# A change to a kernel

A Trainium2 kernel in raw Bass. Each change is traced through the code before it is run; then its result is given, and at the end why.

## The inputs

From the reference program:

~~~python
kernel_name = 'mk_conv_preact_d2_conv_nchw384_r4_25cd39'
_drawn_inputs = setup_inputs
def setup_inputs(seed: int=0):
    np.random.seed(seed)
    _w = jnp.asarray
    def _rec_inputs():
        import jax
        import jax.numpy as jnp
        _gk = jax.random.key(seed)
        x = -0.0002221 + 1 * jax.random.normal(jax.random.fold_in(_gk, 1), (16, 96, 16, 16), jnp.float32)
        return x
    x = _rec_inputs()
    def _L0_conv_setup():
        import jax, jax.numpy as jnp
        import numpy as np
        from jax import lax
        NUM_HEADS = 8
        EPS = 1e-12
        def _l2norm(t):
            n = jnp.sqrt(jnp.sum(t * t, axis=-1, keepdims=True))
            return t / jnp.maximum(n, EPS)
        key = jax.random.key(seed)
        k1, k2, k3, k4 = jax.random.split(key, 4)
        b, c, h, w = (16, 96, 16, 16)
        x = jax.random.normal(k1, (b, c, h, w), dtype=jnp.float32)
        w_qkv = jax.random.normal(k2, (3 * c, c), dtype=jnp.float32) * (1.0 / np.sqrt(c))
        w_dw = jax.random.normal(k3, (3 * c, 1, 3, 3), dtype=jnp.float32) * (1.0 / 3.0)
        w_proj = jax.random.normal(k4, (c, c), dtype=jnp.float32) * (1.0 / np.sqrt(c))
        temperature = jnp.ones((1, NUM_HEADS, 1, 1), dtype=jnp.float32)
        return {'x': x, 'w_qkv': w_qkv, 'w_dw': w_dw, 'w_proj': w_proj, 'temperature': temperature}
    _L0_conv_all = _L0_conv_setup()
    _L0_conv_in = {k: v for k, v in _L0_conv_all.items() if k in ('w_qkv', 'w_dw', 'w_proj', 'temperature')}
    del _L0_conv_all
    def _L1_conv_setup():
        import jax, jax.numpy as jnp
        import numpy as np
        B, C, H, W = (32, 96, 28, 28)
        E, HID, K = (4, 96, 2)
        key = jax.random.key(seed)
        ks = jax.random.split(key, 5)
        x = jax.random.normal(ks[0], (B, C, H, W), jnp.float32)
        gate_w = jax.random.normal(ks[1], (C, E), jnp.float32) * 0.02
        gate_b = jnp.zeros((E,), jnp.float32)
        w1 = jax.random.normal(ks[2], (E, HID, C), jnp.float32) * 0.02
        b1 = jnp.zeros((E, HID), jnp.float32)
        w2 = jax.random.normal(ks[3], (E, C, HID), jnp.float32) * 0.02
        b2 = jnp.zeros((E, C), jnp.float32)
        return {'x': x, 'gate_w': gate_w, 'gate_b': gate_b, 'w1': w1, 'b1': b1, 'w2': w2, 'b2': b2}
    _L1_conv_all = _L1_conv_setup()
    _L1_conv_in = {k: v for k, v in _L1_conv_all.items() if k in ('gate_w', 'gate_b', 'w1', 'b1', 'w2', 'b2')}
    del _L1_conv_all
    return {'x': x, 'L0_conv_w_qkv': _L0_conv_in['w_qkv'], 'L0_conv_w_dw': _L0_conv_in['w_dw'], 'L0_conv_w_proj': _L0_conv_in['w_proj'], 'L0_conv_temperature': _L0_conv_in['temperature'], 'L1_conv_gate_w': _L1_conv_in['gate_w'], 'L1_conv_gate_b': _L1_conv_in['gate_b'], 'L1_conv_w1': _L1_conv_in['w1'], 'L1_conv_b1': _L1_conv_in['b1'], 'L1_conv_w2': _L1_conv_in['w2'], 'L1_conv_b2': _L1_conv_in['b2']}
def setup_inputs(seed=0):
    import zlib
    import numpy as np
    out = dict(_drawn_inputs(seed))
    spreads = {'L0_conv_temperature': (1.0, 0.6),
     'L1_conv_gate_b': (0.0, 0.8),
     'L1_conv_b1': (0.0, 0.335),
     'L1_conv_b2': (0.0, 0.1)}
    factors = {'L1_conv_gate_w': 8.0}
    for name, (base, spread) in spreads.items():
        noise = np.random.default_rng([zlib.crc32(name.encode()), seed]).standard_normal(out[name].shape)
        drawn = base * np.exp(spread * noise) if base else spread * noise
        out[name] = jnp.asarray(drawn.astype(out[name].dtype))
    for name, factor in factors.items():
        out[name] = (out[name] * factor).astype(out[name].dtype)
    return out
~~~

## The kernel

This version passes the check below. Parts that the changes do not touch are left out, as marked.

~~~python
from contextlib import ExitStack
import concourse.bass as bass
from concourse import mybir
ALU = mybir.AluOpType
ACT = mybir.ActivationFunctionType
AX = mybir.AxisListType
F32 = mybir.dt.float32
F16 = mybir.dt.float16
BF16 = mybir.dt.bfloat16
B, C, H, W = 16, 96, 16, 16
HW = H * W
PAIRS = B // 2
T = 2 * HW
TILES = T // 128
TAPS = 9
# ... lines 16 to 18 left out
EXPERTS = 4
ED = EXPERTS * C
MT = ED // 128
QK = 2 * C
GN_EPS = 1e-5
L2_EPS = 1e-12
# ... lines 25 to 32 stand in the diff
NT = PAIRS * TILES
CHUNKS = [(0, 4), (4, PAIRS)]
HT = PAIRS * MT
CHAIN_COLS = [(0, 2), (2, 6), (6, 10), (10, 16), (16, 20), (20, 24), (24, 26), (26, 30), (30, 32)]
TURN_CHAIN = {0: 1, 1: 2, 3: 3, 4: 4, 6: 5, 7: 6}
# ... lines 38 to 46 stand in the diff
    CONST_AT[_n] = (_at, _at + _w)
    _at += _w
CONST_W = _at
def build(nc, x, w_qkv, w_dw, w_proj, temperature, gate_w, gate_b, w1, b1, w2, b2, consts, out):
    ctx = ExitStack()
    with ctx:
        def sb(name, shape, dt=F32):
            return ctx.enter_context(nc.sbuf_tensor(name, shape, dt))
        def sem(name):
            return ctx.enter_context(nc.semaphore(name))
        cst = sb("cst", [128, CONST_W])
        def const(name, parts):
            a, b = CONST_AT[name]
            return cst[0:parts, a:b]
# ... lines 61 to 72 left out
        b2_sb = sb("b2_sb", [EXPERTS, C])
        ones = sb("ones", [128, 128])
# ... lines 75 to 99 left out
        w2T = sb("w2T", [128, MT, C])
        x_sb = sb("x_sb", [C, PAIRS, T])
# ... lines 102 to 135 left out
        hidden = sb("hidden", [128, PAIRS, MT, T])
# ... lines 137 to 145 left out
        tied = sb("tied", [128, NT, 16])
        beaten = sb("beaten", [128, NT, 16])
        rank = sb("rank", [128, NT, EXPERTS])
        chosen = sb("chosen", [128, 2, NT, EXPERTS])
        present = sb("present", [128, 3, 2, EXPERTS])
        top_all = sb("top_all", [128, 2, NT, EXPERTS])
        top = sb("top", [128, 2, NT])
# ... lines 153 to 181 stand in the diff
            return ctx.enter_context(nc.psum_tensor(name, [128, width], F32))
        qk_ps = [ps("qk_ps0"), ps("qk_ps1")]
        v_ps = ps("v_ps", 1024)
        sc_ps = ps("sc_ps")
        small_ps = ps("small_ps")
        out_ps = ps("out_ps")
# ... lines 188 to 194 stand in the diff
        MEAN, DEVI, VAR = 0, 32, 64
        SQ, RK = QK, QK + 4
        COUNT, BIAS = 0, 64
        def logit_ps(p, n=1):
            if p < 3:
                return small_ps[:, 96 + 16 * p:96 + 16 * (p + n)]
# ... lines 201 to 229 left out
        norm_done = sem("norm_done")
# ... lines 231 to 251 left out
        rk_taken = sem("rk_taken")
# ... lines 253 to 260 left out
        x1_done = sem("x1_done")
# ... lines 262 to 272 left out
        g_exp_ready = sem("g_exp_ready")
        top_diff_ready = sem("top_diff_ready")
# ... lines 275 to 290 stand in the diff
        stored = [sem(f"stored{p}") for p in range(2)]
        x_dram = x.rearrange("(i b) c h w -> i c b (h w)", b=2)
        out_dram = out.rearrange("(i b) c h w -> i c b (h w)", b=2)
        def wait(eng, s, value):
            if value > 0:
                eng.wait_ge(s, value)
        def chunk(c):
            return slice(CHUNKS[c][0] * TILES, CHUNKS[c][1] * TILES)
# ... lines 299 to 305 left out
        def v_window(dy, dx):
            at = (1 + dy) * VP + 2 + dx
# ... lines 308 to 310 left out
        def wait_hidden_taken(eng, h):
            if h in RELU_DVE:
                eng.wait_ge(hid_by_dve, by_dve(h))
            else:
                eng.wait_ge(hid_by_act, h + 1 - by_dve(h))
        def gate_beaten(eng, c):
            t = chunk(c)
            eng.wait_ge(compared, 3 * c + 1)
            eng.tensor_tensor(tied[:, t, :], ties[:, t, :],
                              const("tri", 128).unsqueeze(1).broadcast_to([128, t.stop - t.start, 16]), ALU.mult)\
               .then_inc(compared, 1)
            eng.wait_ge(compared, 3 * c + 2)
            eng.tensor_tensor(beaten[:, t, :], tied[:, t, :],
                              beats[:, t, :, :].rearrange("p t e j -> p t (e j)"), ALU.add).then_inc(compared, 1)
# ... lines 325 to 376 left out
        def _(eng):
            eng.dma_start(cst[:, :], consts).then_inc(in_c, 16)
            def copy_late():
# ... lines 380 to 382 left out
                for m in range(MT):
                    a = eng.activation(w2T[:, m, :], out_ps[:, C * (m + 1):C * (m + 2)], ACT.Copy,
                                       scale=w1_back[:, m:m + 1])
# ... lines 386 to 402 left out
            def square_dev(k):
                lo, hi = CHAIN_COLS[k]
                eng.wait_ge(mean_ready, k + 1)
                eng.activation(dev2[:, lo:hi], norm_ps[k][0:C, DEVI + lo:DEVI + hi], ACT.Square).then_inc(dev_ready, 1)
            def normalise(i):
# ... lines 408 to 410 left out
                for b in range(2):
                    a = eng.activation(xs[p][:, b * HW:(b + 1) * HW], x_sb[:, i, b * HW:(b + 1) * HW], ACT.Identity,
                                       scale=rstd[:, 2 * i + b:2 * i + b + 1], bias=shift[:, 2 * i + b:2 * i + b + 1])
# ... lines 414 to 425 left out
            def shift_low(i):
# ... lines 427 to 430 left out
                eng.copy(inner(x_lo[p], 2)[:, :, :, 0:W - 1], src[:, :, :, 1:W]).then_inc(lo_ready, 1)
            def heads_exp(a):
                eng.wait_ge(max_ready, a + 1)
                for b in range(2):
                    e = eng.activation(sc_exp[:, b, :], sc_qk[:, b, :], ACT.Exp, bias=neg_max[:, b:b + 1],
                                       accum_out=sc_sum[:, b:b + 1])
                e.then_inc(exp_ready, 1)
            def take_mix(a):
                eng.wait_ge(mix_done, a + 1)
                wait(eng, out_done, a)
                eng.copy(mix_sb[:, :, :], mix_ps[0:C, 0:QK].rearrange("p (b o) -> p b o", b=2)).then_inc(mix_ready, 1)
            def normalise2(i):
                at = 16 + 2 * i
                eng.wait_ge(norm_done, Y_CHAIN[i] + 1)
                wait(eng, gate_done, i - 3)
                wait(eng, xn2_lo_ready, i - 3)
                for b in range(2):
                    a = eng.activation(xn2[i % 4][:, b * HW:(b + 1) * HW], x_sb[:, i, b * HW:(b + 1) * HW],
                                       ACT.Identity, scale=rstd[:, at + b:at + b + 1], bias=shift[:, at + b:at + b + 1])
                a.then_inc(xn2_ready, 1)
            def high_xn2(i):
                eng.wait_ge(xn2_ready, i + 1)
                eng.copy(xn2_hi[:, i, :], xn2[i % 4][:, :]).then_inc(xn2_hi_ready, 1)
            def relu(h):
                m, n = h // MT, h % MT
                eng.wait_ge(hid_done, h + 1)
                eng.activation(hidden[:, m, n, :], hid_ps[h % 4], ACT.Relu, bias=b1_scaled[:, n:n + 1])\
                   .then_inc(hid_by_act, 1)
            def gate_exps(c):
                eng.wait_ge(g_in_ready, c + 1)
                eng.activation(g_exp[:, chunk(c), :], g_in[:, chunk(c), :], ACT.Exp).then_inc(g_exp_ready, 1)
            def top_exps(c):
                eng.wait_ge(top_diff_ready, c + 1)
                eng.activation(top_exp[:, chunk(c)], top_diff[:, chunk(c)], ACT.Exp).then_inc(top_exp_ready, 1)
            def take_u(n):
# ... lines 466 to 471 stand in the diff
            eng.copy(wv_hi[:, :], out_ps[0:C, 0:C]).then_inc(wv_set, 1)
            shift_high(0)
            high_weights(1)
            high_weights(2)
            for i in range(PAIRS):
# ... lines 477 to 491 left out
                if i >= 5:
                    normalise2(i - 5)
                    high_xn2(i - 5)
                if i == 0:
                    copy_late()
# ... lines 497 to 542 stand in the diff
            for p in range(2):
                for t in (x_a[p], x_lo[p]):
                    for row in (0, H + 1):
                        eng.memset(t[0:C, :, :, row, :], 0.0)
# ... lines 547 to 549 left out
            eng.memset(ones[:, :], 1.0).then_inc(ones_set, 1)
            def low_parts(i):
                p = i % 2
                eng.wait_ge(hi_mid, i + 1)
                wait(eng, tile_done, 4 * (i - 1))
                eng.tensor_tensor(inner(x_lo[p], 1), xs[p][:, :].rearrange("c (b h w) -> c b h w", b=2, w=W),
                                  inner(x_a[p], 1), ALU.subtract).then_inc(lo_mid, 1)
# ... lines 557 to 560 left out
            def sum_squares(a):
                sq = qk_sq[:, :, :].rearrange("p (b h) o -> p b h o", b=2)
                eng.wait_ge(qk_taken, 2 * a + 2)
                eng.tensor_tensor(sq_sum[:, :, :], sq[:, :, 0, :], sq[:, :, 1, :], ALU.add).then_inc(sq_ready, 1)
# ... lines 565 to 587 left out
            sum_squares(7)
            head_rnorm(7)
# ... lines 590 to 616 stand in the diff
                eng.wait_ge(prep, 5)
                for s in range(3):
                    to = sc_ps[0:C, s * C:(s + 1) * C] if s < 2 else out_ps[0:C, 0:C]
                    mm = eng.transpose(to, wqkv_scaled[:, s, :], const("ident", C)[:, 0:C])
                mm.then_inc(wT_ready, 1)
            def prepare_late():
                eng.wait_ge(w1_step, 5)
                eng.transpose(out_ps[0:C, 0:C], wproj_sb[:, :], const("ident", C)[:, 0:C])
                for m in range(MT):
                    eng.transpose(mix_ps[0:C, m * 128:(m + 1) * 128], w1_scaled[:, m, :], const("ident", 128))
                    mm = eng.transpose(out_ps[:, C * (m + 1):C * (m + 2)], w2_sb[:, m * 128:(m + 1) * 128],
                                       const("ident", C)[:, 0:C])
                mm.then_inc(late_T, 1)
            def conv_taps(i, n, first, last):
                p, b, half = i % 2, n // 2, n % 2
                if half == 0 and first == 0:
                    wait(eng, qk_taken, 2 * i + b - 1)
                to = qk_ps[b][:, half * QK:(half + 1) * QK]
                if i == 0 or i == 1 and n == 0:
# ... lines 636 to 638 left out
                    for t in range(first, last):
# ... lines 640 to 646 left out
                        mm = eng.matmul(to, lo, w_a[0:C, t, :], start=False, stop=(t == TAPS - 1),
                                        skip_group_check=True)
                else:
# ... lines 650 to 653 left out
                    for t in range(first, last):
                        dy, dx = t // 3, t % 3
                        eng.matmul(to, window(x_a[p][:, dx, b], half, dy), w_a[:, t, :], start=(t == 0), stop=False,
                                   skip_group_check=True)
                        mm = eng.matmul(to, window(x_b[p][:, dx, b], half, dy), w_b[:, t, :], start=False,
                                        stop=False, skip_group_check=True)
                        if dx == 2:
                            mm = eng.matmul(to, window(x_c[p][:, b], half, dy), w_c[:, dy, :], start=False,
# ... lines 662 to 664 left out
            def keep_warm(n, to=qk_ps[1]):
                for _ in range(n):
                    eng.matmul(to[:, 0:128], ones[:, :], ones[:, :], start=True, stop=True)
            def norm_means(k, gates):
# ... lines 669 to 680 left out
            def norm_vars(k):
                lo, hi = CHAIN_COLS[k]
                eng.wait_ge(vd_ready, k + 1)
                eng.matmul(norm_ps[k][0:C, VAR + lo:VAR + hi], const("avg", C), var_dev[:, lo:hi], start=True, stop=True)\
                   .then_inc(var_ready, 1)
            def project_v(i):
# ... lines 687 to 693 left out
                for b in range(2):
                    to = v_bank[b][0:C, VP:VP + VLEN].rearrange("c (h w) -> c h w", w=VP)[:, :, 2:VP]
                    for n, (wt, xt) in enumerate(((wv_hi, x_a), (wv_lo, x_a), (wv_hi, x_lo))):
                        mm = eng.matmul(to, wt[:, :], inner(xt[p], 1)[:, b], start=(n == 0), stop=(n == 2))
# ... lines 698 to 705 left out
            def norms(a):
# ... lines 707 to 709 left out
                for b in range(2):
                    for kind in range(2):
                        at = SQ + 2 * kind + b
                        mm = eng.matmul(sc_ps[0:C, at:at + 1], sq_sum[:, b, kind * C:(kind + 1) * C],
# ... lines 714 to 719 left out
            def mix_heads(a):
                eng.wait_ge(attn_ready, a + 1)
                if a == 0:
                    eng.wait_ge(late_set, 2)
                    eng.wait_ge(w1_lo_set, 1)
                if a == PAIRS - 1:
                    eng.wait_ge(logit_free, 4)
                for b in range(2):
                    mm = eng.matmul(mix_ps[0:C, b * C:(b + 1) * C], attn[:, b, :], wprojT[:, :], start=True, stop=True)
                mm.then_inc(mix_done, 1)
            def apply_mix(a):
                eng.wait_ge(mix_ready, a + 1)
                eng.wait_ge(tap_done, 8 * (a + 1))
                wait(eng, x1_done, a)
                for b in range(2):
                    mm = eng.matmul(out_ps[0:C, b * HW:(b + 1) * HW], mix_sb[:, b, :],
                                    v_acc[a % 3][:, b, :].rearrange("c (h w) -> c h w", w=VP)[:, :, 0:W],
                                    start=True, stop=True)
                mm.then_inc(out_done, 1)
            def gate(p, chains, mixes):
                eng.wait_ge(xn2_ready, p + 1)
                wait(eng, logit_free, min(p, 5))
                if p < 3:
                    eng.wait_ge(norm_done, chains)
                else:
                    eng.wait_ge(mix_ready, mixes)
                for t in range(TILES):
                    mm = eng.matmul(logit_ps(p)[:, 4 * t:4 * t + 4], xn2[p % 4][:, t * 128:(t + 1) * 128],
                                    gate_w_sb[:, :], start=True, stop=True)
                mm.then_inc(gate_done, 1)
            def first(h):
# ... lines 751 to 759 left out
                to = hid_ps[h % 4]
                eng.matmul(to, w1_hi[:, n, :], xn2_hi[:, m, :], start=True, stop=False)
                eng.matmul(to, w1_lo[:, n, :], xn2_hi[:, m, :], start=False, stop=False)
                eng.matmul(to, w1_hi[:, n, :], xn2_lo[:, m, :], start=False, stop=True).then_inc(hid_done, 1)
# ... lines 764 to 770 left out
            for i in range(PAIRS):
# ... lines 772 to 796 left out
                if i >= 5:
                    gate(i - 5, {5: 5, 6: 6, 7: 7}[i], 0)
# ... lines 799 to 869 stand in the diff
                    eng.wait_ge(logit_free, PAIRS)
                elif i == 1:
                    wait_hidden_taken(eng, HT - 1)
                else:
# ... lines 874 to 887 stand in the diff
                    t = slice(b * HW, (b + 1) * HW)
# ... lines 889 to 912 stand in the diff
            def prep_scales():
                eng.wait_ge(in_w, 32)
                eng.tensor_reduce(max_w[:, :], wqkv_sb[:, :, :], AX.X, ALU.max, apply_absolute_value=True)
                eng.tensor_reduce(max_dw[:, :], wdw_sb[:, :, :], AX.X, ALU.max, apply_absolute_value=True)\
                   .then_inc(prep, 1)
            def combine_scales():
# ... lines 919 to 925 left out
                eng.reciprocal(row_scale[:, :], row_max[:, :]).then_inc(prep, 1)
            def scale_weights():
                eng.wait_ge(prep, 4)
                eng.tensor_tensor(wqkv_scaled[:, :, :], wqkv_sb[:, :, :],
                                  row_scale[:, :].unsqueeze(2).broadcast_to([C, 3, C]), ALU.mult).then_inc(prep, 1)
                eng.tensor_scalar(v_taps[:, :], wdw_sb[:, 2, :], row_max[:, 2:3], 1.0 / X_SCALE,
                                  ALU.mult, ALU.mult).then_inc(prep, 1)
# ... lines 933 to 937 left out
            def low_weights(g):
                eng.wait_ge(wc_hi_set, g + 1)
                eng.tensor_tensor(w_b[0:C, 3 * g:3 * g + 3, :], wc[:, 3 * g:3 * g + 3, :],
                                  w_a[0:C, 3 * g:3 * g + 3, :], ALU.subtract).then_inc(wc_lo_set, 1)
            def prep_weights():
# ... lines 943 to 948 left out
                eng.tensor_tensor(wv_lo[:, :], out_ps[0:C, 0:C], wv_hi[:, :], ALU.subtract).then_inc(wv_set, 1)
# ... lines 950 to 956 left out
            def prep_w1():
# ... lines 958 to 962 left out
                eng.scalar_tensor_tensor(out=w1_top[:, :], in0=abs_b1[:, :], scalar=1.0 / 1024, in1=max_w1[:, :],
                                         op0=ALU.mult, op1=ALU.max).then_inc(w1_step, 1)
# ... lines 965 to 976 left out
            def low_w1():
                eng.wait_ge(late_set, 1)
                eng.tensor_tensor(w1_lo[:, :, :], mix_ps[0:C, 0:ED].rearrange("p (m d) -> p m d", m=MT),
                                  w1_hi[:, :, :], ALU.subtract).then_inc(w1_lo_set, 1)
            def prep_late():
# ... lines 982 to 985 left out
                eng.tensor_tensor(floors[:, :, :], floors[:, :, :], floors[:, :, :], ALU.mult).then_inc(floors_set, 1)
                eng.tensor_tensor(temp_own[:, :], temp_all[:, :],
                                  const("head", C).rearrange("p (h e) -> p h e", e=D)[:, :, 0], ALU.mult)\
                   .then_inc(temp_ready, 1)
                eng.wait_ge(temp_ready, 1)
                eng.tensor_reduce(temp_sb[:, :], temp_own[:, :], AX.X, ALU.add).then_inc(temp_ready, 1)
# ... lines 992 to 997 stand in the diff
                s.then_inc(stats_done, 1)
            def x_stats(i):
                eng.wait_ge(in_x[i], 16)
                image_stats(i, 2 * i)
            def x1_stats(i):
                eng.wait_ge(x1_done, i + 1)
# ... lines 1004 to 1009 left out
            def add_dev(k):
                lo, hi = CHAIN_COLS[k]
                eng.wait_ge(mv_ready, k + 1)
                eng.wait_ge(dev_ready, k + 1)
                eng.tensor_tensor(var_dev[:, lo:hi], mv[:, lo:hi, 1], dev2[:, lo:hi], ALU.add).then_inc(vd_ready, 1)
            def add_eps(k):
                lo, hi = CHAIN_COLS[k]
                eng.wait_ge(var_ready, k + 1)
                eng.tensor_scalar(var_eps[:, lo:hi], norm_ps[k][0:C, VAR + lo:VAR + hi], GN_EPS, X_SCALE ** -2,
                                  ALU.add, ALU.mult).then_inc(eps_ready, 1)
            def make_shift(k):
                lo, hi = CHAIN_COLS[k]
                eng.wait_ge(rstd_ready, k + 1)
                eng.scalar_tensor_tensor(out=shift[:, lo:hi], in0=norm_ps[k][0:C, MEAN + lo:MEAN + hi], scalar=-1.0,
                                         in1=rstd[:, lo:hi], op0=ALU.mult, op1=ALU.mult).then_inc(norm_done, 1)
            OUTER = [(dy, dx) for dy in (-1, 0, 1) for dx in (-1, 0, 1) if (dy, dx) != (0, 0)]
            def taps(i, lo, hi):
                if lo == 0:
                    eng.wait_ge(v_init, i + 1)
                for n in range(lo, hi):
                    dy, dx = OUTER[n]
                    t = 3 * (dy + 1) + dx + 1
                    wait(eng, tap_done, 8 * i + n)
# ... lines 1033 to 1067 left out
            def head_attn(a):
                eng.wait_ge(exp_ready, a + 1)
                eng.reciprocal(sc_rec[:, :], sc_sum[:, :]).then_inc(rec_set, 1)
                eng.wait_ge(rec_set, a + 1)
                wait(eng, mix_done, a)
                for b in range(2):
                    s = eng.scalar_tensor_tensor(out=attn[:, b, :].rearrange("p (h e) -> p h e", h=HEADS),
                                                 in0=sc_exp[:, b, :].unsqueeze(1).broadcast_to([C, HEADS, D]),
                                                 scalar=sc_rec[:, b:b + 1],
                                                 in1=const("head", C).rearrange("p (h e) -> p h e", h=HEADS),
                                                 op0=ALU.mult, op1=ALU.mult)
                s.then_inc(attn_ready, 1)
# ... lines 1080 to 1086 left out
            def relu(h):
                m, n = h // MT, h % MT
                eng.wait_ge(hid_done, h + 1)
                eng.tensor_scalar(hidden[:, m, n, :], hid_ps[h % 4], b1_scaled[:, n:n + 1], 0.0, ALU.add, ALU.max)\
                   .then_inc(hid_by_dve, 1)
            steps = [0]
            def step(ins):
                steps[0] += 1
                ins.then_inc(g_step, 1)
                eng.wait_ge(g_step, steps[0])
            def gate_logits(c):
# ... lines 1098 to 1101 left out
                eng.tensor_tensor(g_in[:, t, :], flat, g_max[:, t].unsqueeze(2).broadcast_to(list(flat.shape)),
                                  ALU.subtract).then_inc(g_in_ready, 1)
# ... lines 1104 to 1126 left out
            def gate_scores(c):
# ... lines 1128 to 1131 left out
                step(eng.tensor_tensor(g_prob[:, t, :], g_exp[:, t, :],
                                       g_rec[:, t].unsqueeze(2).broadcast_to([128, n, EXPERTS]), ALU.mult))
                step(eng.tensor_tensor(top_all[:, :, t, :], chosen[:, :, t, :],
                                       g_prob[:, t, :].unsqueeze(1).broadcast_to([128, 2, n, EXPERTS]), ALU.mult))
                step(eng.tensor_reduce(top[:, :, t], top_all[:, :, t, :], AX.X, ALU.add))
                eng.tensor_tensor(top_diff[:, t], top[:, 1, t], top[:, 0, t], ALU.subtract).then_inc(top_diff_ready, 1)
            def gate_weights(c):
# ... lines 1139 to 1160 stand in the diff
            prep_scales()
            add_dev(0)
            add_eps(0)
            combine_scales()
            make_shift(0)
# ... lines 1166 to 1183 left out
            for i in range(1, PAIRS):
# ... lines 1185 to 1193 left out
                if i in TURN_CHAIN:
                    add_eps(TURN_CHAIN[i])
                taps(i, 5, 6)
                head_factors(i - 1)
                taps(i, 6, 8)
                if i in TURN_CHAIN:
                    make_shift(TURN_CHAIN[i])
# ... lines 1201 to 1208 stand in the diff
                    head_attn(i - 1)
                if i == 1:
                    x_stats(5)
                if i == 2:
                    x_stats(6)
                    x_stats(7)
                if i + 1 in TURN_CHAIN:
# ... lines 1216 to 1221 stand in the diff
            head_max(7)
            add_mix(6)
            take_logits(3)
            head_attn(7)
# ... lines 1226 to 1244 stand in the diff
            gate_weights(0)
            take_logits(5, 3)
            gate_logits(1)
            gate_split(0)
            gate_compare(1)
# ... lines 1250 to 1299 stand in the diff
    t = {n: np.zeros((128, w), np.float32) for n, w in CONSTS}
    t["ident"][:] = np.eye(128)
    same = (c[:, None] // GROUP == c[None, :] // GROUP) / GROUP
    t["avg"][:C] = same
    t["dev"][:C] = np.eye(C) - same
    t["head"][:C] = c[:, None] // D == c[None, :] // D
# ... lines 1306 to 1315 stand in the diff
def kernel(**inputs):
    import numpy as np
# ... lines 1318 to 1321 left out
    named = [(n, np.ascontiguousarray(inputs[n])) for n in _INS] + [("consts", constants())]
# ... lines 1323 to 1329 left out
~~~

## The check

Each version is built for the chip and then run in the instruction-level simulator with its race detector on. The run must end, and the outputs must be finite and agree with the reference within bounds. A version can fail by a data race, a semaphore race, a deadlock, NaN or inf, wrong values, a read of memory that it has not written, or a refusal by the build. The simulator fills memory that was never written with NaN and refuses most reads of bytes that still belong to an earlier tile.

## Change 1, to the kernel above

~~~diff
--- before.py
+++ after.py
@@ -25,8 +25,7 @@
 X_SCALE = 16.0
 W_SCALE = 16.0
 TINY = 1e-20
-URANK = 6
-U = 2 * URANK
+U = 3
 VP = W + 2
 VLEN = H * VP
 PACKS = 6
@@ -38,9 +37,9 @@
 X_CHAIN = [0, 1, 1, 2, 2, 3, 3, 3]
 Y_CHAIN = [4, 4, 5, 5, 6, 7, 7, 8]
 STATS_BEFORE = [1, 3, 5, 9, 10, 12, 13, 15, 16]
-RELU_DVE = (2, 6, 16, 18)
+RELU_DVE = (2, 6, 18, 20, 22)
 CONSTS = [("ident", 128), ("avg", C), ("dev", C), ("head", C), ("slot", D), ("tri", 16),
-          ("sel", 2), ("part", 3)]
+          ("own", 12)]
 CONST_AT = {}
 _at = 0
 for _n, _w in CONSTS:
@@ -153,29 +152,17 @@
         top_diff = sb("top_diff", [128, NT])
         top_exp = sb("top_exp", [128, NT])
         top_den = sb("top_den", [128, NT])
-        top_w = sb("top_w", [128, 2, NT])
-        tw_hi = sb("tw_hi", [128, 2, NT], BF16)
-        tw_rest = sb("tw_rest", [128, 2, NT])
-        tw_mid = sb("tw_mid", [128, 2, NT], BF16)
-        tw_lo = sb("tw_lo", [128, 2, NT], BF16)
+        top_w = sb("top_w", [128, NT])
+        tw_rest = sb("tw_rest", [128, NT])
         u_tok = sb("u_tok", [128, NT, U], BF16)
         ident_bf = sb("ident_bf", [128, 128], BF16)
         u_sb = sb("u_sb", [U, B * HW], BF16)
-        on_rows = sb("on_rows", [U, 2 * EXPERTS])
-        on_cols = sb("on_cols", [EXPERTS, U])
-        spread0 = sb("spread0", [U, EXPERTS])
-        spread1 = sb("spread1", [U, EXPERTS])
-        spread = sb("spread", [U, ED], BF16)
-        bias_hi = sb("bias_hi", [U, C], BF16)
-        bias_rest = sb("bias_rest", [U, C])
-        bias_mid = sb("bias_mid", [U, C], BF16)
-        bias_lo = sb("bias_lo", [U, C], BF16)
-        bias32 = sb("bias32", [U, C])
-        bias_a = sb("bias_a", [U, C])
-        bias_b = sb("bias_b", [U, C])
-        bias_c = sb("bias_c", [U, C])
-        bias_d = sb("bias_d", [U, C])
-        bias_u = sb("bias_u", [U, C], BF16)
+        ones_bf = sb("ones_bf", [U, 128], BF16)
+        slope_e = sb("slope_e", [128, 2, EXPERTS])
+        slope_cols = sb("slope_cols", [EXPERTS, 2])
+        slope_own = sb("slope_own", [128, 2, MT, EXPERTS])
+        slope = sb("slope", [128, 2, MT])
+        bias_col = sb("bias_col", [C, 2])
         h_mixed = [sb(f"h_mixed{p}", [128, MT, T]) for p in range(2)]
         out_sb = xs
         def ps(name, width=512):
@@ -188,7 +175,7 @@
         mix_ps = ps("mix_ps")
         v_bank = [v_ps[:, 0:512], v_ps[:, 512:1024]]
         hid_ps = [qk_ps[0][:, :], qk_ps[1][:, :], v_bank[0], v_bank[1]]
-        coef_ps = hid_ps[0:3]
+        w0_ps = hid_ps[0:2]
         y_ps = [mix_ps[:, :], v_bank[1]]
         uT_bank = [sc_ps, out_ps, sc_ps, out_ps]
         norm_ps = [small_ps[:, 0:96]] * 8 + [sc_ps[:, 256:352]]
@@ -275,16 +262,17 @@
         top_exp_ready = sem("top_exp_ready")
         present_ready = sem("present_ready")
         count_done = sem("count_done")
-        on_cols_ready = sem("on_cols_ready")
-        spread_ready = sem("spread_ready")
+        cols_step = sem("cols_step")
+        slope_ready = sem("slope_ready")
         bias_done = sem("bias_done")
-        bias_copied = sem("bias_copied")
-        bias_step = sem("bias_step")
         bias_ready = sem("bias_ready")
         u_ready = sem("u_ready")
         uT_done = sem("uT_done")
         u_taken = sem("u_taken")
-        coef_done = sem("coef_done")
+        w0_done = sem("w0_done")
+        coef_set = sem("coef_set")
+        x1_biased = sem("x1_biased")
+        second_done = sem("second_done")
         mixed_done = sem("mixed_done")
         y_done = sem("y_done")
         y_taken = sem("y_taken")
@@ -466,6 +454,14 @@
                 eng.wait_ge(uT_done, n + 1)
                 eng.copy(u_sb[:, n * 1024:(n + 1) * 1024],
                          uT_bank[n][0:U, :].bitcast(BF16)[:, 0:1024]).then_inc(u_taken, 1)
+            def coefs(i):
+                eng.wait_ge(w0_done, i + 1)
+                if i == 0:
+                    eng.wait_ge(slope_ready, 1)
+                for m in range(MT):
+                    wait(eng, second_done, MT * (i - 2) + m + 1 if i >= 2 else 0)
+                    eng.activation(h_mixed[i % 2][:, m, :], w0_ps[i % 2], ACT.Identity, scale=slope[:, 0, m:m + 1],
+                                   bias=slope[:, 1, m:m + 1]).then_inc(coef_set, 1)
             square_dev(0)
             normalise(0)
             high_weights(0)
@@ -497,46 +493,54 @@
                 if i == PAIRS - 1:
                     normalise2(3)
                     high_xn2(3)
-                if i >= 1:
+                if 1 <= i < PAIRS - 1:
                     heads_exp(i - 1)
             take_qk(7, 1)
+            heads_exp(6)
+            normalise2(4)
+            relu(0)
             take_mix(6)
-            relu(0)
-            normalise2(4)
             relu(1)
+            high_xn2(4)
             heads_exp(7)
-            high_xn2(4)
+            take_mix(7)
             relu(3)
+            square_dev(7)
             relu(4)
-            take_mix(7)
             gate_exps(0)
-            square_dev(7)
             relu(5)
             square_dev(8)
             normalise2(5)
             normalise2(6)
             relu(7)
             normalise2(7)
+            high_xn2(5)
             relu(8)
+            high_xn2(6)
+            relu(9)
+            high_xn2(7)
+            relu(10)
             top_exps(0)
-            high_xn2(5)
-            relu(9)
-            relu(10)
-            high_xn2(6)
+            relu(11)
+            relu(12)
             gate_exps(1)
-            relu(11)
-            high_xn2(7)
-            for h in (12, 13, 14, 15, 17):
+            for h in (13, 14, 15, 16, 17, 19):
                 relu(h)
             take_u(0)
-            for h in (19, 20, 21, 22, 23):
-                relu(h)
+            relu(21)
+            coefs(0)
+            relu(23)
             eng.wait_ge(bias_done, 1)
-            eng.copy(bias32[:, :], small_ps[0:U, BIAS:BIAS + C]).then_inc(bias_copied, 1)
+            eng.copy(bias_col[:, :], small_ps[0:C, BIAS:BIAS + 2]).then_inc(bias_ready, 1)
+            take_u(1)
+            coefs(1)
             top_exps(1)
-            take_u(1)
+            coefs(2)
             take_u(2)
+            coefs(3)
             take_u(3)
+            for i in range(4, PAIRS):
+                coefs(i)
         @block.gpsimd
         def _(eng):
             eng.memset(minus_half[:, :], -0.5).then_inc(ones_set, 1)
@@ -590,27 +594,9 @@
             low_xn2(4)
             root(7)
             root(8)
-            gate_beaten(eng, 0)
             low_xn2(5)
             low_xn2(6)
             low_xn2(7)
-            steps = [0]
-            def step(ins):
-                steps[0] += 1
-                ins.then_inc(bias_step, 1)
-                eng.wait_ge(bias_step, steps[0])
-            def part(k):
-                return const("part", U)[:, k:k + 1].broadcast_to([U, C])
-            eng.wait_ge(bias_copied, 1)
-            step(eng.tensor_copy(bias_hi[:, :], bias32[:, :]))
-            step(eng.tensor_tensor(bias_rest[:, :], bias32[:, :], bias_hi[:, :], ALU.subtract))
-            step(eng.tensor_copy(bias_mid[:, :], bias_rest[:, :]))
-            step(eng.tensor_tensor(bias_lo[:, :], bias_rest[:, :], bias_mid[:, :], ALU.subtract))
-            eng.tensor_tensor(bias_a[:, :], bias_hi[:, :], part(0), ALU.mult)
-            eng.tensor_tensor(bias_b[:, :], bias_mid[:, :], part(1), ALU.mult)
-            step(eng.tensor_tensor(bias_c[:, :], bias_lo[:, :], part(2), ALU.mult))
-            step(eng.tensor_tensor(bias_d[:, :], bias_a[:, :], bias_b[:, :], ALU.add))
-            eng.tensor_tensor(bias_u[:, :], bias_d[:, :], bias_c[:, :], ALU.add).then_inc(bias_ready, 1)
         @block.tensor
         def _(eng):
             def prepare_qkv():
@@ -799,71 +785,76 @@
                 if i + 1 < PAIRS:
                     project_v(i + 1)
             gram(7)
-            mix_heads(6)
             first(0)
             norms(7)
+            mix_heads(6)
             first(1)
             apply_mix(6)
             spread_rk(7)
             gate(3, 0, 7)
             first(2)
             first(3)
+            mix_heads(7)
             first(4)
-            eng.wait_ge(rk_taken, PAIRS)
-            keep_warm(2, sc_ps[:, 256:512])
-            mix_heads(7)
+            norm_means(7, 3)
+            apply_mix(7)
+            norm_vars(7)
             first(5)
-            apply_mix(7)
-            norm_means(7, 3)
             gate(4, 0, 8)
-            norm_vars(7)
+            norm_means(8, 3)
             first(6)
-            norm_means(8, 3)
+            norm_vars(8)
             first(7)
-            norm_vars(8)
             first(8)
+            gate(5, 0, 8)
             first(9)
-            gate(5, 0, 8)
             first(10)
             gate(6, 0, 8)
             first(11)
+            first(12)
             gate(7, 0, 8)
-            for h in range(12, 18):
+            for h in range(13, 19):
                 first(h)
             def turn_u(n):
+                eng.wait_ge(u_ready, n // 2 + 1)
+                if n == 0:
+                    eng.wait_ge(norm_done, 9)
+                elif n == 1:
+                    eng.wait_ge(x1_done, PAIRS)
+                else:
+                    eng.wait_ge(u_taken, n - 1)
                 for s in range(8):
                     mm = eng.transpose(uT_bank[n][0:U, :].bitcast(BF16)[:, s * 128:(s + 1) * 128],
                                        u_tok[:, 8 * n + s, :], ident_bf[:, :])
                 mm.then_inc(uT_done, 1)
-            first(18)
+            turn_u(0)
             first(19)
             eng.wait_ge(present_ready, 1)
-            eng.wait_ge(norm_done, 9)
             both = present[:, 2, :, :]
-            eng.matmul(small_ps[0:U, COUNT:COUNT + 2 * EXPERTS], ones[:, 0:U], both.rearrange("p r e -> p (r e)"),
+            eng.matmul(small_ps[:, COUNT:COUNT + 2 * EXPERTS], ones[:, :], both.rearrange("p r e -> p (r e)"),
                        start=True, stop=True)
             for r in range(2):
-                mm = eng.matmul(small_ps[0:EXPERTS, 16 + r * URANK:16 + (r + 1) * URANK], both[:, r, :],
-                                ones[:, 0:URANK], start=True, stop=True)
+                mm = eng.matmul(small_ps[0:EXPERTS, 16 + r:17 + r], both[:, r, :], ones[:, 0:1],
+                                start=True, stop=True)
             mm.then_inc(count_done, 1)
             first(20)
             first(21)
-            eng.wait_ge(u_ready, 1)
-            eng.wait_ge(x1_done, PAIRS)
-            turn_u(0)
             turn_u(1)
-            for h in range(22, HT):
-                first(h)
-            eng.wait_ge(on_cols_ready, 1)
-            eng.matmul(small_ps[0:U, BIAS:BIAS + C], on_cols[:, :], b2_sb[:, :], start=True, stop=True)\
+            first(22)
+            def weight(i):
+                if i < 2:
+                    wait_hidden_taken(eng, HT - 4 + i)
+                else:
+                    eng.wait_ge(coef_set, MT * (i - 1))
+                    eng.wait_ge(x1_biased, i - 1)
+                eng.wait_ge(u_taken, i // 2 + 1)
+                eng.matmul(w0_ps[i % 2], ones_bf[:, :], u_sb[:, i * T:(i + 1) * T], start=True, stop=True)\
+                   .then_inc(w0_done, 1)
+            weight(0)
+            first(23)
+            eng.wait_ge(cols_step, 2)
+            eng.matmul(small_ps[0:C, BIAS:BIAS + 2], b2_sb[:, :], slope_cols[:, :], start=True, stop=True)\
                .then_inc(bias_done, 1)
-            def coef(i, m):
-                if i == 0:
-                    wait_hidden_taken(eng, HT - 4 + m)
-                else:
-                    eng.wait_ge(mixed_done, MT * (i - 1) + m + 1)
-                eng.matmul(coef_ps[m], spread[:, m * 128:(m + 1) * 128], u_sb[:, i * T:(i + 1) * T],
-                           start=True, stop=True).then_inc(coef_done, 1)
             def second(i):
                 if i == 0:
                     eng.wait_ge(mix_ready, PAIRS)
@@ -874,14 +865,9 @@
                     eng.wait_ge(y_taken, i - 1)
                 to = y_ps[i % 2][0:C, :]
                 for m in range(MT):
-                    coef(i + 1, m)
                     eng.wait_ge(mixed_done, MT * i + m + 1)
-                    eng.matmul(to, w2T[:, m, :], h_mixed[i % 2][:, m, :], start=(m == 0), stop=False,
-                               skip_group_check=True)
-                if i == 0:
-                    eng.wait_ge(bias_ready, 1)
-                eng.matmul(to, bias_u[:, :], u_sb[:, i * T:(i + 1) * T], start=False, stop=True,
-                           skip_group_check=True).then_inc(y_done, 1)
+                    mm = eng.matmul(to, w2T[:, m, :], h_mixed[i % 2][:, m, :], start=(m == 0), stop=(m == MT - 1))\
+                        .then_inc(second_done, 1)
             def last_second(i):
                 eng.wait_ge(mixed_done, MT * i + MT)
                 for b in range(2):
@@ -889,24 +875,20 @@
                     to = y_ps[1 if b == 0 else 0][0:C, t]
                     eng.wait_ge(y_taken, i - 1 + b)
                     for m in range(MT):
-                        eng.matmul(to, w2T[:, m, :], h_mixed[i % 2][:, m, t], start=(m == 0), stop=False)
-                    eng.matmul(to, bias_u[:, :], u_sb[:, i * T + b * HW:i * T + (b + 1) * HW], start=False, stop=True)\
-                       .then_inc(y_done, 1)
-            eng.wait_ge(spread_ready, 1)
-            eng.wait_ge(u_taken, 1)
-            for m in range(MT):
-                coef(0, m)
+                        mm = eng.matmul(to, w2T[:, m, :], h_mixed[i % 2][:, m, t], start=(m == 0), stop=(m == MT - 1))
+                    mm.then_inc(y_done, 1)
             keep_warm(3, mix_ps[:, 256:512])
             second(0)
-            eng.wait_ge(u_taken, 2)
+            weight(1)
+            turn_u(2)
+            weight(2)
             second(1)
-            eng.wait_ge(u_ready, 2)
-            turn_u(2)
             turn_u(3)
-            second(2)
-            for i in range(3, PAIRS - 1):
-                eng.wait_ge(u_taken, 3 if i < 5 else 4)
+            weight(3)
+            for i in range(2, PAIRS - 1):
                 second(i)
+                if i + 2 < PAIRS:
+                    weight(i + 2)
             last_second(PAIRS - 1)
         @block.vector
         def _(eng):
@@ -992,6 +974,7 @@
                 eng.wait_ge(temp_ready, 2)
                 eng.wait_ge(floors_set, 2)
                 eng.tensor_copy(ident_bf[:, :], const("ident", 128))
+                eng.memset(ones_bf[:, :], 1.0)
             def image_stats(i, at):
                 for b in range(2):
                     s = eng.bn_stats(stats[:, at + b, :], x_sb[:, i, b * HW:(b + 1) * HW])
@@ -1139,22 +1122,13 @@
                 t = chunk(c)
                 eng.wait_ge(top_exp_ready, c + 1)
                 step(eng.tensor_scalar(top_den[:, t], top_exp[:, t], 1.0, None, ALU.add))
-                step(eng.reciprocal(top_w[:, 0, t], top_den[:, t]))
-                step(eng.tensor_tensor(top_w[:, 1, t], top_exp[:, t], top_w[:, 0, t], ALU.mult))
+                step(eng.reciprocal(top_w[:, t], top_den[:, t]))
             def gate_split(c):
                 t = chunk(c)
-                step(eng.tensor_copy(tw_hi[:, :, t], top_w[:, :, t]))
-                step(eng.tensor_tensor(tw_rest[:, :, t], top_w[:, :, t], tw_hi[:, :, t], ALU.subtract))
-                step(eng.tensor_copy(tw_mid[:, :, t], tw_rest[:, :, t]))
-                step(eng.tensor_tensor(tw_lo[:, :, t], tw_rest[:, :, t], tw_mid[:, :, t], ALU.subtract))
-            def gate_parts(c):
-                t = chunk(c)
-                n = t.stop - t.start
-                for part, at, k in ((tw_hi, 0, 3), (tw_mid, 3, 2), (tw_lo, 5, 1)):
-                    s = eng.tensor_copy(
-                        u_tok[:, t, :].rearrange("p t (r u) -> p r t u", r=2)[:, :, :, at:at + k],
-                        part[:, :, t].unsqueeze(3).broadcast_to([128, 2, n, k]))
-                s.then_inc(u_ready, 1)
+                step(eng.tensor_copy(u_tok[:, t, 0], top_w[:, t]))
+                step(eng.tensor_tensor(tw_rest[:, t], top_w[:, t], u_tok[:, t, 0], ALU.subtract))
+                step(eng.tensor_copy(u_tok[:, t, 1], tw_rest[:, t]))
+                eng.tensor_tensor(u_tok[:, t, 2], tw_rest[:, t], u_tok[:, t, 1], ALU.subtract).then_inc(u_ready, 1)
             eng.memset(v_ps[0:C, :], 0.0).then_inc(v_zero, 1)
             x_stats(0)
             channel_means(0)
@@ -1201,8 +1175,6 @@
                 head_max(i - 1)
                 if i >= 2:
                     add_mix(i - 2)
-                if i == PAIRS - 1:
-                    head_attn(i - 1)
                 if i >= 2:
                     x1_stats(i - 2)
                 if i < PAIRS - 1:
@@ -1216,6 +1188,7 @@
                     channel_means(TURN_CHAIN[i + 1])
                 if i >= 5:
                     take_logits(i - 5)
+            head_attn(6)
             head_norms(7)
             head_scores(7)
             head_factors(7)
@@ -1226,19 +1199,20 @@
             x1_stats(6)
             channel_means(7)
             gate_logits(0)
+            add_dev(7)
             relu(2)
             add_mix(7)
-            add_dev(7)
+            add_eps(7)
             x1_stats(7)
             channel_means(8)
-            add_eps(7)
             take_logits(4)
+            make_shift(7)
             gate_compare(0)
             add_dev(8)
-            make_shift(7)
             add_eps(8)
             relu(6)
             make_shift(8)
+            gate_beaten(eng, 0)
             gate_rank(0)
             gate_present(0)
             gate_scores(0)
@@ -1250,50 +1224,58 @@
             gate_beaten(eng, 1)
             gate_rank(1)
             gate_present(1)
-            gate_parts(0)
-            relu(16)
+            relu(18)
             eng.wait_ge(count_done, 1)
-            eng.tensor_scalar(on_rows[:, :], small_ps[0:U, COUNT:COUNT + 2 * EXPERTS], 1.0, None, ALU.min)
-            eng.tensor_scalar(on_cols[:, :], small_ps[0:EXPERTS, 16:16 + U], 1.0, None, ALU.min)\
-               .then_inc(on_cols_ready, 1)
-            eng.wait_ge(on_cols_ready, 1)
-            step(eng.tensor_scalar(spread0[:, :], on_rows[:, 0:EXPERTS], const("sel", U)[:, 0:1], None, ALU.mult))
-            step(eng.scalar_tensor_tensor(out=spread1[:, :], in0=on_rows[:, EXPERTS:2 * EXPERTS],
-                                          scalar=const("sel", U)[:, 1:2], in1=spread0[:, :],
-                                          op0=ALU.mult, op1=ALU.add))
-            eng.tensor_copy(spread[:, :].rearrange("p (e d) -> p e d", e=EXPERTS),
-                            spread1[:, :].unsqueeze(2).broadcast_to([U, EXPERTS, C])).then_inc(spread_ready, 1)
-            relu(18)
+            eng.tensor_scalar(slope_e[:, 1, :], small_ps[:, COUNT + EXPERTS:COUNT + 2 * EXPERTS], 1.0, None, ALU.min)
+            step(eng.tensor_scalar(slope_cols[:, 1:2], small_ps[0:EXPERTS, 17:18], 1.0, None, ALU.min))
+            eng.scalar_tensor_tensor(out=slope_e[:, 0, :], in0=small_ps[:, COUNT:COUNT + EXPERTS], scalar=1.0,
+                                     in1=slope_e[:, 1, :], op0=ALU.min, op1=ALU.subtract).then_inc(cols_step, 1)
+            eng.scalar_tensor_tensor(out=slope_cols[:, 0:1], in0=small_ps[0:EXPERTS, 16:17], scalar=1.0,
+                                     in1=slope_cols[:, 1:2], op0=ALU.min, op1=ALU.subtract).then_inc(cols_step, 1)
+            eng.wait_ge(cols_step, 1)
+            step(eng.tensor_tensor(slope_own[:, :, :, :], slope_e[:, :, :].unsqueeze(2).broadcast_to([128, 2, MT, EXPERTS]),
+                                   const("own", 128).rearrange("p (m e) -> p m e", m=MT).unsqueeze(1)
+                                   .broadcast_to([128, 2, MT, EXPERTS]), ALU.mult))
+            eng.tensor_reduce(slope[:, :, :], slope_own[:, :, :, :], AX.X, ALU.add).then_inc(slope_ready, 1)
+            relu(20)
+            relu(22)
             def mix(i):
-                wait(eng, y_done, i - 1)
                 for m in range(MT):
                     wait_hidden_taken(eng, MT * i + m)
-                    eng.wait_ge(coef_done, MT * i + m + 1)
-                    eng.tensor_tensor(h_mixed[i % 2][:, m, :], hidden[:, i, m, :], coef_ps[m], ALU.mult)\
+                    eng.wait_ge(coef_set, MT * i + m + 1)
+                    eng.tensor_tensor(h_mixed[i % 2][:, m, :], h_mixed[i % 2][:, m, :], hidden[:, i, m, :], ALU.mult)\
                        .then_inc(mixed_done, 1)
+            def add_bias(i):
+                eng.wait_ge(w0_done, i + 1)
+                if i == 0:
+                    eng.wait_ge(bias_ready, 1)
+                eng.scalar_tensor_tensor(out=x_sb[:, i, :], in0=w0_ps[i % 2][0:C, :], scalar=bias_col[:, 0:1],
+                                         in1=x_sb[:, i, :], op0=ALU.mult, op1=ALU.add).then_inc(x1_biased, 1)
             def add(i):
-                eng.wait_ge(y_done, i + 1)
+                eng.wait_ge(second_done, MT * (i + 1))
+                eng.wait_ge(x1_biased, i + 1)
                 wait(eng, stored[i % 2], 16 * (i // 2))
-                eng.tensor_tensor(out_sb[i % 2][:, :], x_sb[:, i, :], y_ps[i % 2][0:C, :], ALU.add)\
-                   .then_inc(y_taken, 1)
+                eng.scalar_tensor_tensor(out=out_sb[i % 2][:, :], in0=y_ps[i % 2][0:C, :], scalar=bias_col[:, 1:2],
+                                         in1=x_sb[:, i, :], op0=ALU.add, op1=ALU.add).then_inc(y_taken, 1)
             mix(0)
             gate_scores(1)
-            mix(1)
             gate_weights(1)
             gate_split(1)
-            gate_parts(1)
+            add_bias(0)
+            mix(1)
+            add_bias(1)
             add(0)
-            mix(2)
-            add(1)
-            for i in range(3, PAIRS):
+            for i in range(2, PAIRS):
                 mix(i)
+                add_bias(i)
                 add(i - 1)
             for b in range(2):
                 t = slice(b * HW, (b + 1) * HW)
-                eng.wait_ge(y_done, PAIRS + b)
+                eng.wait_ge(y_done, b + 1)
+                eng.wait_ge(x1_biased, PAIRS)
                 eng.wait_ge(stored[1], 16 * (PAIRS // 2 - 1))
-                eng.tensor_tensor(out_sb[1][:, t], x_sb[:, PAIRS - 1, t], y_ps[1 - b][0:C, t], ALU.add)\
-                   .then_inc(y_taken, 1)
+                eng.scalar_tensor_tensor(out=out_sb[1][:, t], in0=y_ps[1 - b][0:C, t], scalar=bias_col[:, 1:2],
+                                         in1=x_sb[:, PAIRS - 1, t], op0=ALU.add, op1=ALU.add).then_inc(y_taken, 1)
 def constants():
     import numpy as np
     c = np.arange(C)
@@ -1306,10 +1288,8 @@
     t["slot"][:C] = c[:, None] % D == np.arange(D)[None, :]
     e = np.arange(EXPERTS)
     t["tri"][:] = (e[None, :] < e[:, None]).reshape(1, 16)
-    bias_part = [0, 1, 2, 0, 1, 0]
-    for k in range(U):
-        t["sel"][k, k // URANK] = bias_part[k % URANK] == 0
-        t["part"][k, bias_part[k % URANK]] = 1.0
+    row = np.arange(128)[:, None] + 128 * np.arange(MT)[None, :]
+    t["own"][:] = (row[:, :, None] // C == e[None, None, :]).reshape(128, MT * EXPERTS)
     return np.concatenate([t[n] for n, _ in CONSTS], axis=1)
 _INS = ["x", "L0_conv_w_qkv", "L0_conv_w_dw", "L0_conv_w_proj", "L0_conv_temperature", "L1_conv_gate_w",
         "L1_conv_gate_b", "L1_conv_w1", "L1_conv_b1", "L1_conv_w2", "L1_conv_b2"]
~~~

### Trace

1. The hunks in order.
- Constants: `U` 12 to 3, `RELU_DVE` to (2,6,18,20,22), constant "own" (12 columns) for "sel" and "part".
- Buffers: `top_w` and `tw_rest` lose an axis; `ones_bf`, `slope_e`, `slope_cols`, `slope_own`, `slope`, `bias_col` are new.
- PSUM: `w0_ps` is `hid_ps[0:2]`, replacing `coef_ps`.
- Semaphores: five removed, six added (`cols_step`, `slope_ready`, `w0_done`, `coef_set`, `x1_biased`, `second_done`).
- Scalar: `coefs(i)` added, `heads_exp(6)` moved after `take_qk(7, 1)`, tail reordered.
- GpSimd: `gate_beaten` and the bias split removed.
- Tensor: tail reordered, `weight(i)` added, bias matmuls dropped from `second`.
- Vector: slopes, `gate_split` into `u_tok`, in-place `mix`, `add_bias`, final adds.
- `constants()`: "own" filled.

2. Arithmetic. The old coefficient is w0·on0 + w1·on1, with w1 = 1 − w0. The new one is `slope[:,0]`·w0 + `slope[:,1]`, with slopes on0 − on1 and on1. `top_diff` is top1 − top0, so 1/(1+exp) is w0. "own" has shape [128,3,4] and compares (p+128m)//96 with e, which is the expert of hidden row 128m+p. The bias matmul gives [C,2] = b2ᵀ·`slope_cols`; column 0 is multiplied by w0 in `add_bias` and column 1 is added in `add`. The algebra agrees. Three bf16 parts of w0 are summed by a ones matmul in fp32, so precision holds.

3. Slope hazards. `slope_e[:,1]` is written without a wait, then `step(...)` on `slope_cols[:,1:2]` waits before `slope_e[:,0]` reads it. Is the earlier write covered? Vector is strict FIFO and that wait is for a later instruction's completion, so it is. `cols_step` 1 belongs to `slope_e[:,0]` and 2 to `slope_cols[:,0:1]`, both from Vector in order; Vector waits for 1 and Tensor for 2. `slope_own` is waited through `step`. Each scalar_tensor_tensor has one PSUM tensor input.

4. Who writes `ones_bf`? A Vector memset in `prep_late`. Tensor first reads it in `weight(0)`, after `turn_u(1)` has waited for `u_ready` from much later Vector work.

5. ReLU counts. Scalar now runs 0,1,3,4,5,7 to 12, then 13 to 17, 19, 21, 23: nineteen. Vector runs 2,6,18,20,22: five. The total is 24 with each queue ascending, as the count form in `wait_hidden_taken` needs. The body of `by_dve` is left out.

6. Head 6 and 7 order. Tensor: `first(0)`, `norms(7)`, `mix_heads(6)`. The last needs `attn_ready` 7, from `head_attn(6)` after the Vector loop, which needs `heads_exp(6)` right after `take_qk(7,1)`. `head_max(6)` is inside the loop at i=7. `take_mix(6)` follows `relu(0)`, whose matmul is already issued. `mix_heads(7)` needs attention 7 and `logit_free` 4; Vector reaches `take_logits(3)` and `head_attn(7)` before `relu(2)`, and Scalar reaches `heads_exp(7)` after `relu(1)`. No cycle closes here.

7. Chains 7 and 8. `norm_vars(7)` waits for `add_dev(7)`, which needs `square_dev(7)` after `relu(3)`; `first(3)` and `norm_means(7)` are earlier on Tensor. `norm_vars(8)` follows `first(6)`; `add_dev(8)` follows `take_logits(4)`, fed by `gate(4,0,8)`, and `make_shift(7)`, fed by `root(7)`. `square_dev(8)` needs `relu(5)`, whose `first(5)` is earlier. `gate_beaten(eng, 0)` now sits on Vector between `gate_compare(0)` and `gate_rank(0)`, with its own `compared` waits. This section runs through.

8. Could `top_exps(0)` block? It needs `gate_scores(0)`, before `take_logits(5,3)` on Vector. `gate_exps(1)` needs logits 5 to 7: `gate(7)` follows `first(12)`, which needs `relu(8)`, ahead of both on Scalar.

9. Transposes. `turn_u(0)` writes `sc_ps` after `u_ready` 1 and `norm_done` 9; the latter covers `make_shift(8)` and, transitively, `square_dev(8)`. `turn_u(1)` writes `out_ps` after `x1_done` 8. `turn_u(2)` waits `u_taken` 1 and `turn_u(3)` waits 2, the previous reader of each bank. Each output is 128 aligned bf16 slots, an even run, as the Trainium skill's PSUM page requires for 2-byte transposes. Count matmuls on `small_ps` come after `norm_done` 9; the bias matmul comes after `cols_step` 2, the last Vector read of that bank.

10. First tail trips. `weight(0)` needs hidden 20 taken and `u_taken` 1. `take_u(0)` comes after `relu(19)` and before `relu(21)`, so nothing it needs lies behind `weight(0)`. `coefs(0)` waits `w0_done` 1 and `slope_ready`; `relu(23)` behind it needs `first(23)`, just after `weight(0)`. `keep_warm` on `mix_ps` follows `weight(0)`, hence Vector's `relu(20)`, after `take_logits(5, 3)`. `mix(0)` feeds `second(0)`.
`weight(1)` needs hidden 21, giving `coefs(1)`, then `top_exps(1)`. Its `gate_scores(1)` comes right after `mix(0)`. `gate_split(1)` gives `u_ready` 2 for `turn_u(2)`.

11. `weight(2)` waits `coef_set` 3, `x1_biased` 1, `u_taken` 2. Is `add_bias(0)` reachable? It follows `gate_split(1)` and needs `bias_ready`, set on Scalar before `take_u(1)`. Yes. `coefs(2)` needs `second_done` 1 to 3 from `second(0)`. `second(1)` needs hidden 23 for `v_bank[1]`. `weight(3)` waits 6, 2, 2.

12. Middle and last. Trip i=4: `second(4)` waits `y_taken` 3 (`add(2)`, Vector trip 3) and `mixed_done` 13 to 15; `weight(6)` waits `coef_set` 15, `x1_biased` 5, `u_taken` 4. All have producers ahead. `coefs(7)` waits `second_done` 16 to 18, from `second(5)`. `last_second(7)` waits `y_taken` 6 for bank 1 and 7 for bank 0; seven adds precede it. `y_done` is now raised only twice, and Vector waits 1 and 2.

13. Do Scalar `coefs(i)` and Vector `add_bias(i)` read one PSUM bank together? The PSUM page of the Trainium skill says concurrent reads by two engines collide in a bank and quadrant. `add_bias(i)` waits `w0_done`, but `mix(i)` precedes it for i = 0, 1 and every loop trip, and its third `coef_set` wait is for 3i+3, so all three Scalar reads have completed. The overwrite by `weight(i+2)` waits for both readers.

14. `h_mixed[i % 2]` is rewritten by Scalar only after `second_done` for the same m, and Tensor's read followed the in-place Vector write. `x_sb` in `add_bias` was last read by Scalar in `normalise2`, which precedes every `coef_set`. `add` waits `x1_biased` for Vector's own write; the last adds wait for 8.

15. Space shrinks and one semaphore is added. The bodies of `first` and `norm_means` are partly left out; nothing printed conflicts with their new positions. The riskiest new access is the bank `w0_ps[i % 2]` shared by Scalar and Vector, closed by `eng.wait_ge(coef_set, MT * i + m + 1)` in `mix`. No fault was found, and the forecast is that the version passes.

Verdict before the run: it passes the check (chance of passing: 85 in 100).

### Result

The version passed the check. It also gave the right result on a Trainium2 chip.

## Why change 1 passed

A near version failed with a data race:

~~~text
RaceCondition: Single-core race (core 0)
READ(x_sb) without proper synchronization with prior op WRITE(x_sb) which is DVE instruction #385, but this READ is only synchronized with DVE instructions through #384.
Prior Instruction I-2804 : DVE TensorScalarPtr wait:S[w0_done]>=8 out=[dt.float32@x_sb_set+3584:[[4096, 96], [1, 512]]] in=[dt.float32@qk_ps1_set:[[512, 96], [1, 512]], dt.float32@bias_col_set:[[2, 96], [1, 1]], dt.float32@x_sb_set+3584:[[4096, 96], [1, 512]]] op0=AluOpType.mult reverse0=False op1=AluOpType.add reverse1=False apply_transpose=False is_tensor_scalar_addr=False is_scalar_tensor_tensor=True is_tensor_tensor_scan=False negate_second_output=False  update:S[x1_biased]++1
[cut]
~~~

From that version to this one:

~~~diff
--- before.py
+++ after.py
@@ -1273,4 +1273,5 @@
                 t = slice(b * HW, (b + 1) * HW)
                 eng.wait_ge(y_done, b + 1)
+                eng.wait_ge(x1_biased, PAIRS)
                 eng.wait_ge(stored[1], 16 * (PAIRS // 2 - 1))
                 eng.scalar_tensor_tensor(out=out_sb[1][:, t], in0=y_ps[1 - b][0:C, t], scalar=bias_col[:, 1:2],
~~~

The easiest place to break is the closing loop on Vector. `add_bias(7)` now writes `x_sb[:, 7, :]` in place, and the two closing `scalar_tensor_tensor` instructions read that slice on the same engine. `eng.wait_ge(x1_biased, PAIRS)` orders them.

The near version lacks exactly that line. Its prior write waits `w0_done` >= 8 and writes at offset 3584 = 7·512, so it is `add_bias(7)`, DVE #385. The message does not name the reader; the b = 0 closing instruction is likely.

That read waits `y_done` 1. `last_second(7)` raises it after `mixed_done` 24, which `mix(7)` completes just before `add_bias(7)`. Its other wait, `y_taken` 6, is `add(5)`, earlier still. The chain therefore reaches only #384, as the message says. The b = 1 half needs `y_taken` 7, from `add(6)`, which is behind #385.

The deciding rule, from the message, is that a read must be synchronized with the completed write. The Trainium skill's Vector page agrees that program order alone does not make a same-engine read after write safe, but it also measures that one intervening Vector op removes the staleness. `add(6)` intervenes here. Harm on a chip from the near version: not run.

`add(i)` carries the same guard, `eng.wait_ge(x1_biased, i + 1)`.

The trace in hindsight. The forecast was right. Step 14 decided it: it noted that `add` waits `x1_biased` for Vector's own write and that "the last adds wait for 8". The near version shows that this wait is needed, though the trace named the shared `w0_ps` bank of step 13 as the riskiest access. Steps 5 to 8 leaned on bodies that are left out, such as `by_dve`, `take_logits` and `first`. The pass settles, for the simulator, the open doubts about the new positions of `first` and `norm_means`. The separate chip run shows a right result there.

To carry over. When a change makes a Vector instruction update a buffer in place and a later Vector instruction reads it, trace each reader's waits, the peeled last trip included, to the completion of that exact write; a wait through another engine may reach only the instruction before it.
